# Multi-head graph attention with feed-forward, layer normalisation and message passing

A Trainium2 kernel in raw Bass, and a series of changes to it. Each change is traced through the code, then its result is given.

The kernel processes one graph per batch entry as a software pipeline: `program` runs a prologue, a first iteration, a `Fori` body over the middle entries and two closing iterations, and `now` selects the `"heads"`, `"ahead"` and `"behind"` parts. The attention units follow the order of `UNITS`: two heads of a graph, the output attention of the previous graph, and two more heads. TensorE does matmuls and transposes into eight PSUM banks, ScalarE does exponentials and high-part copies, VectorE does low parts, maxima and statistics, GpSimd does slopes, row scaling and deviations, and the sync engine moves `x` and `out`. All buffers are fixed SBUF tensors and PSUM banks that the iterations reuse. Beside each engine's queue order, only semaphores order the work, also between instructions of one engine, and in the iterations their thresholds are counts computed from the unit number `n` or the graph index.

## The inputs

The reference program's inputs, by name, type and shape:

~~~text
x: float32 [16, 512, 256]
adj: int32 [512, 512]
L0_gnn_W_heads: float32 [4, 256, 256]
L0_gnn_a_heads: float32 [4, 512]
L0_gnn_W_out: float32 [1024, 256]
L0_gnn_a_out: float32 [512]
L0_gnn_w1: float32 [256, 256]
L0_gnn_b1: float32 [256]
L0_gnn_w2: float32 [256, 256]
L0_gnn_b2: float32 [256]
L0_gnn_ln_gamma: float32 [256]
L0_gnn_ln_beta: float32 [256]
L1_gnn_W: float32 [256, 512]
L1_gnn_b: float32 [256]
~~~

## The kernel

This version passes the check below. Parts that the changes do not touch are left out, as marked.

~~~python
from contextlib import ExitStack
import concourse.bass as bass
from concourse import mybir
F32 = mybir.dt.float32
F32R = mybir.dt.float32r
BF16 = mybir.dt.bfloat16
I32 = mybir.dt.int32
ALU = mybir.AluOpType
ACT = mybir.ActivationFunctionType
AX = mybir.AxisListType
P = 128
SLOPE = 0.01
EPS = 1e-5
MASKED = -float(2 ** 100)
OUT = "out"
UNITS = [0, 1, OUT, 2, 3]
TR, GA, OT, AC = (0, 1), (2, 3), (4, 5), (6, 7)
PROLOGUE = [("hT", "ahead", TR), ("feat", "ahead", GA), ("row0", "ahead", GA[:1]), ("proj0", "ahead", (3, 2)),
            ("proj1", "ahead", (3, 2)), ("row1", "ahead", GA[1:])]
ITERATION = [("tr0", "heads", TR + TR), ("featout", "behind", GA[:1]), ("rowout", "behind", GA[1:]),
             ("proj2", "heads", GA), ("tr1", "heads", TR + TR), ("row2", "heads", GA[:1]),
             ("proj3", "heads", (3, 2)), ("trout", "behind", TR + TR), ("row3", "heads", GA[1:]),
             ("tr2", "heads", TR + TR), ("ffn1", "behind", GA), ("tr3", "heads", TR + TR),
             ("hT", "ahead", TR), ("feat", "ahead", GA), ("row0", "ahead", GA[:1]),
             ("ffn2", "behind", (3, 2)), ("proj0", "ahead", (3, 2)), ("h3T", "behind", TR),
             ("proj1", "ahead", (3, 2)), ("row1", "ahead", GA[1:]), ("lin", "behind", GA + GA),
             ("msg", "behind", GA)]
def banks(steps, who):
    at, last = {}, {}
    for step, whose, taken in steps:
        for n, bank in enumerate(taken):
            if whose in who:
                at[step, n] = (bank, last.get(bank))
                last[bank] = (step, n)
    return at
def gnn_kernel(nc, x, adj, W_heads, a_heads, W_out, a_out, w1, b1, w2, b2, ln_gamma, ln_beta, W_msg, b_msg, out):
    NB, N, F = x.shape
    H, _, O = W_heads.shape
    NT, KC, HC = N // P, F // P, H * O // P
    LAST = NB
    def unit(u, i):
        if isinstance(i, int) and i == 0:
            return u
        if isinstance(i, int) and i == NB:
            return len(UNITS) * i - 1
        return len(UNITS) * i - 1 + UNITS.index(u)
    ctx = ExitStack()
    with ctx:
        def sb(name, shape, dt=F32):
            return ctx.enter_context(nc.sbuf_tensor(name, shape, dt))
        def sem(name):
            return ctx.enter_context(nc.semaphore(name))
        def pair(name, shape):
            return sb(name + "_hi", shape, F32R), sb(name + "_lo", shape, F32R)
# ... lines 55 to 74 left out
        hT = pair("hT", [P, KC, N])
        feat = sb("feat", [2 * H, N])
        featrow = sb("featrow", [64, N], F32R)
        f1col = sb("f1col", [P, NT, 2 * H])
# ... lines 79 to 93 left out
        WM = pair("WM", [P, NT, O])
# ... lines 95 to 107 left out
        ps = [ctx.enter_context(nc.psum_tensor(f"bank{k}", [P, 512], F32)) for k in range(8)]
        ld_adj, ld_heads, ld_const, ld_wout, ld_ffn = (sem(k) for k in ("ld_adj", "ld_heads", "ld_const", "ld_wout", "ld_ffn"))
        ids_step = sem("ids_step")
        ids_made = sem("ids_made")
        step = sem("step")
        adj_float = sem("adj_float")
# ... lines 114 to 118 left out
        u_row, u_rowc = sem("u_row"), sem("u_rowc")
        u_q = sem("u_q")
        u_s, u_m = sem("u_s"), sem("u_m")
        u_w, u_l = sem("u_w"), sem("u_l")
        u_e, u_r, u_n = sem("u_e"), sem("u_r"), sem("u_n")
        u_tr, u_hi, u_lo = sem("u_tr"), sem("u_hi"), sem("u_lo")
        u_at = sem("u_at")
        u_E, u_E1, u_y = sem("u_E"), sem("u_E1"), sem("u_y")
        u_yh, u_yl = sem("u_yh"), sem("u_yl")
        ln_sum = [sem(f"ln_sum{k}") for k in range(3)]
        ln_mv = [sem(f"ln_mv{k}") for k in range(3)]
        ln_ve = [sem(f"ln_ve{k}") for k in range(3)]
        ln_rs = [sem(f"ln_rs{k}") for k in range(3)]
        a_x, a_h = sem("a_x"), sem("a_h")
        a_T, a_Th, a_Tl = sem("a_T"), sem("a_Th"), sem("a_Tl")
        a_f, a_fe, a_fh, a_fl = sem("a_f"), sem("a_fe"), sem("a_fh"), sem("a_fl")
        a_c, a_cc, a_cn = sem("a_c"), sem("a_cc"), sem("a_cn")
        w_mm = [sem("w_mm01"), sem("w_mm23")]
        w_hi = [sem("w_hi01"), sem("w_hi23")]
        w_lo = [sem("w_lo01"), sem("w_lo23")]
        acc = sem("acc")
        b_x = sem("b_x")
        b_Wh, b_Wl = sem("b_Wh"), sem("b_Wl")
        b_junk, b_fo, b_fn = sem("b_junk"), sem("b_fo"), sem("b_fn")
        b_fT, b_fTh, b_fTl = sem("b_fT"), sem("b_fTh"), sem("b_fTl")
        b_1, b_r, b_rh, b_rl = sem("b_1"), sem("b_r"), sem("b_rh"), sem("b_rl")
        b_2, b_y = sem("b_2"), sem("b_y")
        b_xb, b_z, b_x2 = sem("b_xb"), sem("b_z"), sem("b_x2")
        b_xd, b_h3 = sem("b_xd"), sem("b_h3")
        b_T, b_Th, b_Tl = sem("b_T"), sem("b_Th"), sem("b_Tl")
        b_l, b_mh, b_ml, b_mi = sem("b_l"), sem("b_mh"), sem("b_ml"), sem("b_mi")
        b_g, b_o, b_out = sem("b_g"), sem("b_o"), sem("b_out")
        ALL = slice(None)
        def cols(k, w=P):
            return slice(k * w, (k + 1) * w)
        def cut(t, *ix):
            return t[0][ix], t[1][ix]
        def f32(ap):
            return ap.bitcast(F32)
        def wait_apart(eng, sem, value):
            if not isinstance(value, int):
                value = eng.snap(value)
                eng.wait_ge(ids_made, 5)
            eng.wait_ge(sem, value)
        def later(value):
            return not isinstance(value, int) or value > 0
        def program(eng, prologue, iteration):
            prologue()
            iteration(0, ("heads", "ahead"))
            with eng.Fori(1, NB - 1) as i:
                iteration(i, ("heads", "ahead", "behind"))
            iteration(NB - 1, ("heads", "behind"))
            iteration(NB, ("behind",))
        BANK = {k: v[0] for steps in (PROLOGUE, ITERATION) for k, v in banks(steps, ("heads", "ahead", "behind")).items()}
        def psum(name, n):
            return ps[BANK[name, n]]
        def wflat(t):
            return t[:, :, :].rearrange("p t o -> p (t o)")
        heads_w = wflat(p).rearrange("p (k h o) -> p k h o", k=KC, h=H)
        wout_w = wflat(p).rearrange("p (k o) -> p k o", k=HC)
        avec = [wflat(x2).rearrange("p (h o) -> p h o", h=2), wflat(y).rearrange("p (h o) -> p h o", h=2)]
        msg_w = xb[:, :, :].rearrange("p (t k) o -> p t (k o)", t=KC)
        relu_y = wflat(y).rearrange("p (k n) -> p k n", k=KC)
        pick_f = yb[0:64, :, :].rearrange("p k n -> p (k n)")[:, 0:5 * P].rearrange("p (s n) -> p s n", s=5)
        def outputs(u):
            return oh if u == OUT else h2[u % 2]
        def scalars(u):
            if u == OUT:
                return fo[:, :, 0], foneg[:, :]
            return f1col[:, :, u], f1neg[:, :, u]
        block = ctx.enter_context(nc.Block())
        @block.sync
        def _(sp):
            def prologue():
                sp.dma_start(wflat(q).bitcast(I32).rearrange("p (t n) -> p t n", t=NT),
                             adj.rearrange("(t p) j -> p t j", p=P)).then_inc(ld_adj, 16)
                sp.dma_start(xa[:, :, :], x[0].rearrange("(t p) f -> p t f", p=P)).then_inc(a_x, 16)
                for h in range(H):
                    sp.dma_start(heads_w[:, :, h, :], W_heads[h].rearrange("(k p) o -> p k o", p=P)).then_inc(ld_heads, 16)
                for k in range(2):
                    sp.dma_start(avec[k], a_heads[2 * k:2 * k + 2, :].partition_broadcast(P)).then_inc(ld_const, 16)
                sp.dma_start(aout[:, :], a_out.partition_broadcast(P)).then_inc(ld_const, 16)
                for dst, src in ((gamma[:, :], ln_gamma), (beta[:, :], ln_beta), (b2row[:, :], b2), (junk[:, 0, :], b_msg)):
                    sp.dma_start(dst, src.partition_broadcast(P)).then_inc(ld_const, 16)
                sp.dma_start(b1col[:, :], b1.rearrange("(k p) -> p k", p=P), allow_slow_non_contiguous=True).then_inc(ld_const, 16)
                sp.dma_start(msg_w, W_msg.rearrange("(t p) n -> p t n", p=P)).then_inc(ld_const, 16)
                sp.wait_ge(heads_taken, 1)
                sp.dma_start(wout_w, W_out.rearrange("(k p) o -> p k o", p=P)).then_inc(ld_wout, 16)
                sp.wait_ge(avec_taken, 1)
                for k, w in enumerate((w1, w2)):
                    sp.dma_start(y[:, KC * k:KC * (k + 1), :], w.rearrange("(k p) o -> p k o", p=P)).then_inc(ld_ffn, 16)
                sp.wait_ge(setT, NT + KC)
            def iteration(i, now):
                if "ahead" in now:
                    sp.wait_ge(a_T, KC * i + KC)
                    sp.dma_start(xa[:, :, :], x[i + 1].rearrange("(t p) f -> p t f", p=P)).then_inc(a_x, 16)
                if "behind" in now:
                    c = i - 1
                    sp.wait_ge(b_out, 16 * c)
                    sp.dma_start(xb[:, :, :], x[c].rearrange("(t p) f -> p t f", p=P)).then_inc(b_x, 16)
                    sp.wait_ge(b_o, 2 * c + 2)
                    sp.dma_start(out[c].rearrange("(t p) f -> p t f", p=P), xb[:, :, :]).then_inc(b_out, 16)
            program(sp, prologue, iteration)
            sp.wait_ge(b_out, 16 * NB)
        @block.tensor
        def _(pe):
            mm, tp = nc.tensor.matmul, nc.tensor.transpose
            place = {"now": None, "at": None}
            def read(name, n, i):
                b, c, nxt = i, (None if i is None else i - 1), (0 if i is None else i + 1)
                if name[:2] == "tr":
                    u = OUT if name == "trout" else int(name[2:])
                    return u_lo, NT * unit(u, i) + n + 1
                if name[:3] == "row":
                    u = OUT if name == "rowout" else int(name[3:])
                    return u_rowc, (unit(u, nxt) if u in (0, 1) else unit(u, i)) + 1
                if name[:4] == "proj":
                    h = int(name[4:])
                    return w_lo[h // 2], 4 * (nxt if h < 2 else b) + 2 * (h % 2) + n + 1
                return {"hT": (a_Tl, lambda: KC * nxt + n + 1), "feat": ((a_fh, a_cc)[n % 2], lambda: nxt + 1),
                        "featout": (b_fTl, lambda: c + 1), "ffn1": (b_r, lambda: KC * c + n + 1),
                        "ffn2": (b_y, lambda: 2 * c + n + 1), "h3T": (b_Tl, lambda: KC * c + n + 1),
                        "lin": (b_mi, lambda: NT * c + n + 1), "msg": (b_o, lambda: 2 * c + n + 1)}[name]
            def bank(i, name, n):
                k, last = place["at"][name, n]
                if last is not None:
                    done, value = read(*last, i)
                    pe.wait_ge(done, value() if callable(value) else value)
                elif i is None:
                    pe.wait_ge(setT_used, NT + KC)
                elif k in TR:
                    if "heads" in place["now"]:
                        pe.wait_ge(a_Tl, KC * i + KC)
                    if not isinstance(i, int) or i > 1:
                        pe.wait_ge(b_Tl, KC * (i - 1))
                else:
                    if "heads" in place["now"]:
                        pe.wait_ge(u_rowc, unit(1, i) + 1)
                        pe.wait_ge(w_lo[0], 4 * i + 4)
                    if not isinstance(i, int) or i > 1:
                        pe.wait_ge(b_mi, NT * (i - 1))
                        pe.wait_ge(b_o, 2 * (i - 1))
                return ps[k]
            def split3(to, lhs, rhs, first, last):
                mm(to, lhs[0], rhs[0], start=first, stop=False, skip_group_check=True)
                mm(to, lhs[0], rhs[1], start=False, stop=False, skip_group_check=True)
                return mm(to, lhs[1], rhs[0], start=False, stop=last, skip_group_check=True)
            def make_hT(i, b):
                pe.wait_ge(a_h, b + 1)
                for k in range(KC):
                    to = bank(i, "hT", k)
                    for t in range(NT):
                        last = tp(to[:, cols(t)], xa[:, t, cols(k)], ident[:, :])
                    last.then_inc(a_T, 1)
            def features(i, b):
                pe.wait_ge(a_Tl, KC * b + KC)
                to = bank(i, "feat", 0)
                for k in range(KC):
                    last = split3(to[0:2 * H, :], cut(Wa, ALL, k), cut(hT, ALL, k), k == 0, k == KC - 1)
                last.then_inc(a_f, 1)
                wait_apart(pe, a_fe, b + 1)
                to = bank(i, "feat", 1)
                for t in range(NT):
                    last = tp(to[:, cols(t, 2 * H)], feat[:, cols(t)], ident[0:2 * H, 0:2 * H])
                last.then_inc(a_c, 1)
            def spread(i, b, u):
                if u == OUT:
                    pe.wait_ge(b_fTl, b + 1)
                    pe.wait_ge(b_fTh, b + 1)
                    to = bank(i, "rowout", 0)
                    mm(to[:, :], pick[:, 0, :], forow[:, :], start=True, stop=True).then_inc(u_row, 1)
                else:
                    pe.wait_ge(a_fl, b + 1)
                    pe.wait_ge(a_fh, b + 1)
                    to = bank(i, f"row{u}", 0)
                    mm(to[:, :], pick[:, 1 + u, :], featrow[:, :], start=True, stop=True).then_inc(u_row, 1)
            def project(i, b, h):
                for half in range(2):
                    to = bank(i, f"proj{h}", half)
                    for tt in range(2):
                        for k in range(KC):
                            last = split3(to[:, cols(tt, O)], cut(hT, ALL, k, cols(2 * half + tt)),
                                          cut(Wp, ALL, k, cols(h, O)), k == 0 and tt == 0, k == KC - 1)
                    last.then_inc(w_mm[h // 2], 1)
            def transposes(i, u):
                n = unit(u, i)
                pe.wait_ge(u_n, NT * n + NT)
                for jt in range(NT):
                    to = bank(i, f"tr{u}", jt)
                    for t in range(NT):
                        last = tp(to[:, cols(t)], p[:, t, cols(jt)], ident[:, :])
                    last.then_inc(u_tr, 1)
            def attention(i, b, u):
# ... lines 312 to 316 left out
                for jt in range(NT):
                    pe.wait_ge(u_lo, NT * n + jt + 1)
                    for ot in range(KC):
                        if jt == 0 and later(n):
                            pe.wait_ge(u_y, KC * (n - 1) + ot + 1)
                        val = cut(WM, ALL, jt, cols(ot)) if u == OUT else cut(Wh, ALL, u % 2, jt, cols(ot))
                        last = split3(ps[OT[ot]][:, :], val, cut(pT, ALL, jt), jt == 0, jt == NT - 1)
                    last.then_inc(u_at, 1)
            def out_project(n, h, b):
                pe.wait_ge(u_yl, KC * n + KC)
                for half in range(2):
                    if h == 0 and later(b):
                        pe.wait_ge(b_fo, b)
                    for tt in range(2):
                        for k in range(KC):
                            last = split3(ps[AC[half]][:, cols(tt, O)], cut(h2[h % 2], ALL, k, cols(2 * half + tt)),
                                          cut(Wo, ALL, KC * h + k), h == 0 and k == 0 and tt == 0,
                                          h == H - 1 and k == KC - 1)
                last.then_inc(acc, 1)
            def out_features(i, c):
                pe.wait_ge(b_fo, c + 1)
                to = bank(i, "featout", 0)
                for t in range(NT):
                    last = tp(to[0:2, cols(t)], fo[:, t, :], ident[:, :])
                last.then_inc(b_fT, 1)
            def ffn_up(i, c):
                pe.wait_ge(u_yl, KC * unit(OUT, i) + KC)
                for dt in range(KC):
                    to = bank(i, "ffn1", dt)
                    for k in range(KC):
                        last = split3(to[:, :], cut(F1, ALL, k, cols(dt)), cut(oh, ALL, k), k == 0, k == KC - 1)
                    last.then_inc(b_1, 1)
            def ffn_down(i, c):
                pe.wait_ge(b_rl, KC * c + KC)
                for half in range(2):
                    to = bank(i, "ffn2", half)
                    for tt in range(2):
                        t = 2 * half + tt
# ... lines 355 to 361 left out
            def make_h3T(i, c):
                pe.wait_ge(b_h3, c + 1)
                for k in range(KC):
                    to = bank(i, "h3T", k)
                    for t in range(NT):
                        last = tp(to[:, cols(t)], y[:, t, cols(k)], ident[:, :])
                    last.then_inc(b_T, 1)
            def messages(i, c):
                pe.wait_ge(b_Tl, KC * c + KC)
                for t in range(NT):
                    to = bank(i, "lin", t)
                    for k in range(KC):
                        last = split3(to[:, :], cut(oh, ALL, k, cols(t)), cut(WmT, ALL, k), k == 0, k == KC - 1)
                    last.then_inc(b_l, 1)
            def gather(i, c):
                pe.wait_ge(b_ml, NT * c + NT)
                for half in range(2):
                    to = bank(i, "msg", half)
                    for tt in range(2):
                        for jt in range(NT):
                            last = split3(to[:, cols(tt, O)], cut(adjT, ALL, jt, cols(2 * half + tt)), cut(WM, ALL, jt),
                                          jt == 0 and tt == 0, jt == NT - 1)
                    last.then_inc(b_g, 1)
            def prologue():
                pe.wait_ge(ids_made, 3)
                pe.wait_ge(adj_float, 1)
                for jt in range(NT):
# ... lines 389 to 394 left out
                for k in range(KC):
                    pe.wait_ge(setT_used, NT - 1 + k)
                    for half in range(2):
                        for ot in range(KC):
                            last = tp(ps[k][:, half * O + ot * P:half * O + (ot + 1) * P],
                                      msg_w[:, ot, half * F + k * P:half * F + (k + 1) * P], ident[:, :])
                    last.then_inc(setT, 1)
                pe.wait_ge(weights_set, 1)
# ... lines 403 to 464 left out
        def _(act):
            def copy(out_ap, in_ap):
                return nc.scalar.activation(out_ap, in_ap, ACT.Copy)
            def split_hT(b):
                if later(b):
                    act.wait_ge(w_mm[1], 4 * b)
                for k in range(KC):
                    act.wait_ge(a_T, KC * b + k + 1)
                    nc.scalar.activation(hT[0][:, k, :], psum("hT", k)[:, :], ACT.Relu).then_inc(a_Th, 1)
            def feature_rows(b, last_unit):
                act.wait_ge(a_f, b + 1)
                if later(b):
                    act.wait_ge(a_c, b)
                    act.wait_ge(a_fl, b)
                copy(feat[:, :], psum("feat", 0)[0:2 * H, :]).then_inc(a_fe, 1)
                if later(b):
                    act.wait_ge(u_row, last_unit + 1)
                copy(featrow[0:2 * H, :], psum("feat", 0)[0:2 * H, :]).then_inc(a_fh, 1)
                act.wait_ge(a_c, b + 1)
                if later(b):
                    act.wait_ge(u_m, last_unit + 1)
                    act.wait_ge(a_cn, b)
                copy(f1col[:, :, :], psum("feat", 1)[:, 0:2 * H * NT].rearrange("p (t h) -> p t h", t=NT)).then_inc(a_cc, 1)
            def row_copy(n, u):
                act.wait_ge(u_row, n + 1)
                if later(n):
                    act.wait_ge(u_q, NT * n)
                copy(row[:, :], psum("rowout" if u == OUT else f"row{u}", 0)[:, :]).then_inc(u_rowc, 1)
            def values(b, h, user):
                if user is not None:
                    act.wait_ge(u_at, NT * user + NT)
                for half in range(2):
                    act.wait_ge(w_mm[h // 2], 4 * b + 2 * (h % 2) + half + 1)
                    copy(Wh[0][:, h % 2, cols(half, 2), :],
                         psum(f"proj{h}", half)[:, :].rearrange("p (t o) -> p t o", t=2)).then_inc(w_hi[h // 2], 1)
            def exps(n):
                act.wait_ge(u_m, n + 1)
                if later(n):
                    act.wait_ge(u_r, n)
                for t in range(NT):
                    act.wait_ge(u_l, NT * n + t + 1)
                    nc.scalar.activation(p[:, t, :], q[:, t, :], ACT.Exp, bias=nb[:, t:t + 1],
                                         accum_out=rsum[:, t:t + 1]).then_inc(u_e, 1)
            def prob_hi(n, u):
                for jt in range(NT):
                    act.wait_ge(u_tr, NT * n + jt + 1)
                    if later(n):
                        act.wait_ge(u_at, NT * (n - 1) + jt + 1)
                    copy(pT[0][:, jt, :], psum(f"tr{u}", jt)[:, :]).then_inc(u_hi, 1)
            def elu_exp(n):
                act.wait_ge(u_at, NT * n + NT)
                for ot in range(KC):
                    if later(n):
                        act.wait_ge(u_yl, KC * (n - 1) + ot + 1)
                    nc.scalar.activation(yb[:, ot, :], ps[OT[ot]][:, :], ACT.Exp).then_inc(u_E, 1)
            def out_values(c):
                act.wait_ge(acc, 4 * c + 4)
                if later(c):
                    act.wait_ge(b_g, 2 * c)
                for half in range(2):
                    copy(WM[0][:, cols(half, 2), :],
                         ps[AC[half]][:, :].rearrange("p (t o) -> p t o", t=2)).then_inc(b_Wh, 1)
            def out_rows(c, n):
                act.wait_ge(b_fT, c + 1)
                if later(c):
                    act.wait_ge(u_row, n)
                copy(forow[0:2, :], psum("featout", 0)[0:2, :]).then_inc(b_fTh, 1)
            def ffn_relu(c):
                if later(c):
                    act.wait_ge(b_T, KC * c)
                for dt in range(KC):
                    act.wait_ge(b_1, KC * c + dt + 1)
                    nc.scalar.activation(relu_y[:, dt, :], psum("ffn1", dt)[:, :], ACT.Relu,
                                         bias=b1col[:, dt:dt + 1]).then_inc(b_r, 1)
            def split_h3T(c):
                act.wait_ge(b_2, 2 * c + 2)
                for k in range(KC):
                    act.wait_ge(b_T, KC * c + k + 1)
                    nc.scalar.activation(oh[0][:, k, :], psum("h3T", k)[:, :], ACT.Relu).then_inc(b_Th, 1)
            def message_hi(c, n):
                act.wait_ge(u_at, NT * n + NT)
                for t in range(NT):
                    act.wait_ge(b_l, NT * c + t + 1)
                    copy(WM[0][:, t, :], psum("lin", t)[:, O:2 * O]).then_inc(b_mh, 1)
            def prologue():
                act.wait_ge(ld_const, 16 * 9)
                split_hT(0)
                act.wait_ge(ids_made, 5)
                feature_rows(0, None)
                row_copy(0, 0)
                values(0, 0, None)
                exps(0)
                values(0, 1, None)
                row_copy(1, 1)
# ... lines 559 to 599 left out
                if heads:
                    elu_exp(unit(3, i))
                if ahead:
                    values(b + 1, 0, unit(2, i))
                    exps(unit(0, i + 1))
                if behind:
                    split_h3T(c)
                if ahead:
                    values(b + 1, 1, unit(3, i))
                    row_copy(unit(1, i + 1), 1)
                if behind:
                    message_hi(c, unit(OUT, i))
            program(act, prologue, iteration)
        @block.vector
        def _(dve):
            tt, ts, stt = nc.vector.tensor_tensor, nc.vector.tensor_scalar, nc.vector.scalar_tensor_tensor
            def statistics(k, src, b):
                for t in range(NT):
                    last = nc.vector.bn_stats(stats[k][:, t, :], src[:, t, :])
                last.then_inc(ln_sum[k], 1)
                wait_apart(dve, ln_sum[k], b + 1)
                for t in range(NT):
                    last = nc.vector.bn_aggr(mv[k][:, t, :], stats[k][:, t, :])
                last.then_inc(ln_mv[k], 1)
            def normalise(k, to, src, b, done):
                dve.wait_ge(ln_rs[k], b + 1)
                for t in range(NT):
                    last = ts(to[:, t, :], src[:, t, :], mv[k][:, t, 0:1], rstd[k][:, t:t + 1], ALU.subtract, ALU.mult)
                last.then_inc(done, 1)
            def lo_hT(b):
                for k in range(KC):
                    dve.wait_ge(a_Th, KC * b + k + 1)
                    stt(hT[1][:, k, :], psum("hT", k)[:, :], 0.0, f32(hT[0][:, k, :]), ALU.max, ALU.subtract)\
                        .then_inc(a_Tl, 1)
            def feature_lo(b, last_unit):
                dve.wait_ge(a_fe, b + 1)
                dve.wait_ge(a_fh, b + 1)
                tt(featrow[32:32 + 2 * H, :], feat[:, :], f32(featrow[0:2 * H, :]), ALU.subtract).then_inc(a_fl, 1)
                dve.wait_ge(a_cc, b + 1)
                if later(b):
                    dve.wait_ge(u_w, NT * last_unit + NT)
                ts(f1neg[:, :, :], f1col[:, :, 0:H], -(1.0 - SLOPE), None, ALU.mult).then_inc(a_cn, 1)
            def masked(n, u):
                dve.wait_ge(u_rowc, n + 1)
                if later(n):
                    wait_apart(dve, u_e, NT * n)
                for t in range(NT):
                    nc.vector.tensor_tensor_reduce(out=q[:, t, :], in0=mask[:, t, :], in1=row[:, :], scale=1.0, scalar=-3e38,
                                                   op0=ALU.add, op1=ALU.max, accum_out=g[:, t:t + 1]).then_inc(u_q, 1)
                dve.wait_ge(u_q, NT * n + NT)
                f1, _ = scalars(u)
                tt(s[:, :], g[:, :], f1, ALU.add).then_inc(u_s, 1)
                dve.wait_ge(u_s, 2 * n + 1)
                stt(m[:, :], s[:, :], SLOPE, s[:, :], ALU.mult, ALU.max).then_inc(u_s, 1)
                dve.wait_ge(u_s, 2 * n + 2)
                tt(nb[:, :], f1, m[:, :], ALU.subtract).then_inc(u_m, 1)
            def leaky(n):
                for t in range(NT):
                    dve.wait_ge(u_w, NT * n + t + 1)
                    tt(q[:, t, :], q[:, t, :], p[:, t, :], ALU.max).then_inc(u_l, 1)
            def inverse(n):
                dve.wait_ge(u_e, NT * n + NT)
                if later(n):
                    dve.wait_ge(u_n, NT * n)
                nc.vector.reciprocal(rinv[:, :], rsum[:, :]).then_inc(u_r, 1)
            def prob_lo(n, u):
                for jt in range(NT):
                    dve.wait_ge(u_hi, NT * n + jt + 1)
                    tt(pT[1][:, jt, :], psum(f"tr{u}", jt)[:, :], f32(pT[0][:, jt, :]), ALU.subtract).then_inc(u_lo, 1)
            def elu(n):
                for ot in range(KC):
                    dve.wait_ge(u_E1, KC * n + ot + 1)
                    stt(yb[:, ot, :], yb[:, ot, :], 0.0, ps[OT[ot]][:, :], ALU.min, ALU.max).then_inc(u_y, 1)
            def values_lo(b, h):
                for half in range(2):
                    dve.wait_ge(w_hi[h // 2], 4 * b + 2 * (h % 2) + half + 1)
                    tt(Wh[1][:, h % 2, cols(half, 2), :], psum(f"proj{h}", half)[:, :].rearrange("p (t o) -> p t o", t=2),
                       f32(Wh[0][:, h % 2, cols(half, 2), :]), ALU.subtract).then_inc(w_lo[h // 2], 1)
# ... lines 678 to 688 left out
                            dve.wait_ge(b_junk, 7 * c + k - 1)
                        last = nc.vector.tensor_tensor_reduce(
                            out=junk[:, j, :], in0=ps[AC[t // 2]][:, cols(t % 2, O)], in1=aout[:, cols(j, O)],
                            scale=1.0, scalar=0.0, op0=ALU.mult, op1=ALU.add, accum_out=fo[:, t, j:j + 1])
                        last.then_inc(b_junk if k < 7 else b_fo, 1)
                dve.wait_ge(b_fo, c + 1)
                ts(foneg[:, :], fo[:, :, 0], -(1.0 - SLOPE), None, ALU.mult).then_inc(b_fn, 1)
            def out_rows_lo(c):
                dve.wait_ge(b_fTh, c + 1)
                tt(forow[32:34, :], psum("featout", 0)[0:2, :], f32(forow[0:2, :]), ALU.subtract).then_inc(b_fTl, 1)
            def ffn_bias(c):
                dve.wait_ge(b_rl, KC * c + KC)
                for half in range(2):
                    dve.wait_ge(b_2, 2 * c + half + 1)
                    for t2 in range(2):
                        last = tt(y[:, 2 * half + t2, :], psum("ffn2", half)[:, cols(t2, O)], b2row[:, :], ALU.add)
                    last.then_inc(b_y, 1)
                dve.wait_ge(b_y, 2 * c + 2)
                statistics(1, y, c)
            def new_x(c):
                dve.wait_ge(ln_mv[1], c + 1)
                for t in range(NT):
                    last = stt(y[:, t, :], y[:, t, :], mv[1][:, t, 0:1], gamma[:, :], ALU.subtract, ALU.mult)
                last.then_inc(b_z, 1)
                dve.wait_ge(b_z, c + 1)
                dve.wait_ge(ln_rs[1], c + 1)
                dve.wait_ge(b_xb, c + 1)
                for t in range(NT):
                    last = stt(x2[:, t, :], y[:, t, :], rstd[1][:, t:t + 1], xb[:, t, :], ALU.mult, ALU.add)
                last.then_inc(b_x2, 1)
                dve.wait_ge(b_x2, c + 1)
                statistics(2, x2, c)
            def lo_h3T(c):
                for k in range(KC):
                    dve.wait_ge(b_Th, KC * c + k + 1)
                    stt(oh[1][:, k, :], psum("h3T", k)[:, :], 0.0, f32(oh[0][:, k, :]), ALU.max, ALU.subtract)\
                        .then_inc(b_Tl, 1)
            def message_lo(c):
                dve.wait_ge(b_xd, c + 1)
                for t in range(NT):
                    dve.wait_ge(b_mh, NT * c + t + 1)
                    tt(WM[1][:, t, :], psum("lin", t)[:, O:2 * O], f32(WM[0][:, t, :]), ALU.subtract).then_inc(b_ml, 1)
                    stt(xb[:, t, :], psum("lin", t)[:, 0:O], deg[:, t:t + 1], xb[:, t, :], ALU.mult, ALU.add)\
                        .then_inc(b_mi, 1)
            def result(c):
                for half in range(2):
                    dve.wait_ge(b_g, 2 * c + half + 1)
                    dve.wait_ge(b_mi, NT * c + 2 * half + 2)
                    tt(xb[:, cols(half, 2), :], psum("msg", half)[:, :].rearrange("p (t o) -> p t o", t=2),
                       xb[:, cols(half, 2), :], ALU.add).then_inc(b_o, 1)
            def prologue():
                steps = [0]
                def link(ins):
                    steps[0] += 1
                    ins.then_inc(step, 1)
                    dve.wait_ge(step, steps[0])
                def split(to, src):
                    link(nc.vector.tensor_copy(to[0], src))
                    return tt(to[1], src, f32(to[0]), ALU.subtract)
# ... lines 748 to 846 left out
                    elu(unit(3, i))
                if ahead:
                    leaky(unit(0, i + 1))
                    values_lo(b + 1, 0)
                    inverse(unit(0, i + 1))
                if behind:
                    new_x(c)
                    normalise(2, y, x2, c, b_h3)
                    lo_h3T(c)
                if ahead:
                    values_lo(b + 1, 1)
                    masked(unit(1, i + 1), 1)
                if behind:
                    message_lo(c)
                    result(c)
            program(dve, prologue, iteration)
        @block.gpsimd
        def _(pool):
            tt, ts = nc.gpsimd.tensor_tensor, nc.gpsimd.tensor_scalar
            def deviation(k, b):
                wait_apart(pool, ln_mv[k], b + 1)
                ts(ve[k][:, :], mv[k][:, :, 1], 1.0, EPS, ALU.mult, ALU.add).then_inc(ln_ve[k], 1)
                pool.wait_ge(ln_ve[k], b + 1)
                tt(rstd[k][:, :], ve[k][:, :], rsq[:, :], ALU.pow).then_inc(ln_rs[k], 1)
            def other_slope(n, u):
                if later(n):
                    pool.wait_ge(u_tr, NT * n)
                _, f1n = scalars(u)
                for t in range(NT):
                    wait_apart(pool, u_q, NT * n + t + 1)
                    ts(p[:, t, :], q[:, t, :], SLOPE, f1n[:, t:t + 1], ALU.mult, ALU.add).then_inc(u_w, 1)
            def normalise_rows(n):
                wait_apart(pool, u_r, n + 1)
                for t in range(NT):
                    ts(p[:, t, :], p[:, t, :], rinv[:, t:t + 1], 1.0, ALU.mult, ALU.mult).then_inc(u_n, 1)
            def elu_parts(n, u, free):
                for ot in range(KC):
                    wait_apart(pool, u_E, KC * n + ot + 1)
                    ts(yb[:, ot, :], yb[:, ot, :], 1.0, -1.0, ALU.mult, ALU.add).then_inc(u_E1, 1)
                if free is not None:
                    pool.wait_ge(*free)
                to = outputs(u)
                for ot in range(KC):
                    wait_apart(pool, u_y, KC * n + ot + 1)
                    ts(to[0][:, ot, :], yb[:, ot, :], 1.0, 1.0, ALU.mult, ALU.mult).then_inc(u_yh, 1)
                for ot in range(KC):
                    pool.wait_ge(u_yh, KC * n + ot + 1)
                    tt(to[1][:, ot, :], yb[:, ot, :], f32(to[0][:, ot, :]), ALU.subtract).then_inc(u_yl, 1)
            def head_free(b, h):
                count = 4 * b + h - 1
                return (acc, count) if later(count) else None
            def relu_parts(c):
                if later(c):
                    pool.wait_ge(b_2, 2 * c)
                for dt in range(KC):
                    wait_apart(pool, b_r, KC * c + dt + 1)
                    ts(r[0][:, dt, :], relu_y[:, dt, :], 1.0, 1.0, ALU.mult, ALU.mult).then_inc(b_rh, 1)
                for dt in range(KC):
                    pool.wait_ge(b_rh, KC * c + dt + 1)
                    tt(r[1][:, dt, :], relu_y[:, dt, :], f32(r[0][:, dt, :]), ALU.subtract).then_inc(b_rl, 1)
            def add_beta(c):
                pool.wait_ge(b_x, 16 * c + 16)
                for t in range(NT):
                    last = tt(xb[:, t, :], xb[:, t, :], beta[:, :], ALU.add)
                last.then_inc(b_xb, 1)
            def add_degree_bias(c):
                pool.wait_ge(b_x2, c + 1)
                tt(xb[:, :, :], x2[:, :, :], degb[:, :, :], ALU.add).then_inc(b_xd, 1)
            def prologue():
                nc.gpsimd.memset(ident[:, :], 0.0).then_inc(ids_step, 1)
                nc.gpsimd.memset(pick_f, 0.0).then_inc(ids_step, 1)
                nc.gpsimd.memset(rsq[:, :], -0.5)
                pool.wait_ge(ids_step, 2)
                nc.gpsimd.affine_select(out=ident[:, :], in_=ident[:, :], compare_op=ALU.not_equal, fill=1.0, base=0,
                                        pattern=[[-1, P]], channel_multiplier=1).then_inc(ids_made, 1)
                for k, shift in enumerate((0, 32)):
                    nc.gpsimd.affine_select(out=pick_f[:, 0, :], in_=pick_f[:, 0, :], compare_op=ALU.not_equal, fill=1.0,
                                            base=-(1 + shift), pattern=[[0, P]], channel_multiplier=1)
                    nc.gpsimd.affine_select(out=pick_f[:, 1:5, :], in_=pick_f[:, 1:5, :], compare_op=ALU.not_equal, fill=1.0,
                                            base=-(H + shift), pattern=[[-1, H], [0, P]], channel_multiplier=1).then_inc(ids_step, 1)
                    pool.wait_ge(ids_step, 3 + k)
                wait_apart(pool, ids_made, 1)
                ts(ident_r[:, :], ident[:, :], 1.0, 1.0, ALU.mult, ALU.mult).then_inc(ids_made, 1)
                ts(pick[:, :, :], pick_f, 1.0, 1.0, ALU.mult, ALU.mult).then_inc(ids_made, 1)
                nc.gpsimd.memset(featrow[:, :].bitcast(F32), 0.0).then_inc(ids_made, 1)
                nc.gpsimd.memset(forow[:, :].bitcast(F32), 0.0).then_inc(ids_made, 1)
                pool.wait_ge(ids_made, 5)
                deviation(0, 0)
                other_slope(0, 0)
                normalise_rows(0)
            def iteration(i, now):
                heads, ahead, behind = ("heads" in now), ("ahead" in now), ("behind" in now)
                b, c = i, i - 1
                if heads:
                    other_slope(unit(1, i), 1)
                    normalise_rows(unit(1, i))
                    elu_parts(unit(0, i), 0, head_free(b, 0))
                if behind:
                    add_beta(c)
                    pool.wait_ge(b_fn, c + 1)
                    other_slope(unit(OUT, i), OUT)
                    normalise_rows(unit(OUT, i))
# ... lines 949 to 963 left out
                if ahead:
                    pool.wait_ge(a_cn, b + 2)
                    other_slope(unit(0, i + 1), 0)
                if behind:
# ... lines 968 to 972 left out
                if behind:
                    add_degree_bias(c)
                    deviation(2, c)
            program(pool, prologue, iteration)
_INS = ["x", "adj", "L0_gnn_W_heads", "L0_gnn_a_heads", "L0_gnn_W_out", "L0_gnn_a_out", "L0_gnn_w1", "L0_gnn_b1",
        "L0_gnn_w2", "L0_gnn_b2", "L0_gnn_ln_gamma", "L0_gnn_ln_beta", "L1_gnn_W", "L1_gnn_b"]
def kernel(**inputs):
# ... lines 980 to 985 left out
    for name in _INS:
        a = _np.ascontiguousarray(inputs[name])
        arrays[f"in_{name}"] = a
        args.append(nc.dram_tensor(f"in_{name}", a.shape, _mybir.dt.from_np(a.dtype), kind="ExternalInput").ap())
    shape = arrays["in_x"].shape
    args.append(nc.dram_tensor("out_0", shape, _mybir.dt.float32, kind="ExternalOutput").ap())
# ... lines 992 to 995 left out
~~~

## The check

Each version is built for the chip and then run in the instruction-level simulator with its race detector on. The run must end, and the outputs must be finite and agree with the reference within bounds. A version can fail by a data race (a PSUM bank conflict among them), a semaphore race, a deadlock, NaN or inf, wrong values, a read of memory that it has not written, or a refusal by the build. The simulator fills memory that was never written with NaN and refuses most reads of bytes that still belong to an earlier tile.

## Change 1, to the kernel above

~~~diff
--- before.py
+++ after.py
@@ -881,7 +881,7 @@
                     ts(p[:, t, :], p[:, t, :], rinv[:, t:t + 1], 1.0, ALU.mult, ALU.mult).then_inc(u_n, 1)
             def elu_parts(n, u, free):
                 for ot in range(KC):
-                    wait_apart(pool, u_E, KC * n + ot + 1)
+                    pool.wait_ge(u_E, KC * n + ot + 1)
                     ts(yb[:, ot, :], yb[:, ot, :], 1.0, -1.0, ALU.mult, ALU.add).then_inc(u_E1, 1)
                 if free is not None:
                     pool.wait_ge(*free)
~~~

The change replaces `wait_apart` with a plain `pool.wait_ge` for `u_E` in `elu_parts`, so the loop-dependent threshold is neither snapped nor preceded by the wait on `ids_made`. Two things are to be checked: whether the unsnapped `KC * n + ot + 1` gives the right threshold inside the `Fori` body, and whether each `ts` on `yb[:, ot, :]` still starts only after `elu_exp` has written that slice.

`wait_apart` snaps the value and waits for `ids_made` only when the value is not an `int`, so both steps existed only in the `Fori` body. There `unit(0, i)` is 5i - 1, one more than `unit(3, i - 1)`, which is 5i - 2. The expression depends on `i`, which keeps its value through a trip, and `pool.wait_ge(u_yh, KC * n + ot + 1)` in the same function already waits on the same unsnapped expression. `ids_made` gets its five increments in the GpSimd prologue, which itself waits for 5, so the dropped wait held nothing back. The threshold is the same number.

`elu_exp(n)` writes `yb[:, ot, :]` on ScalarE and each write carries `.then_inc(u_E, 1)`, so a unit adds KC = 2. ScalarE's queue is strict FIFO, so 2n + ot + 1 is reached when slice `ot` of unit n has been written, and the `ts` starts after that. ScalarE rewrites the slice only after `u_yl` has counted the GpSimd `tt` that reads it last. Both places hold.

Verdict: it passes the check.

Result: the version passed the check.

## Change 2, on top of change 1

~~~diff
--- before.py
+++ after.py
@@ -155,11 +155,6 @@
             return t[0][ix], t[1][ix]
         def f32(ap):
             return ap.bitcast(F32)
-        def wait_apart(eng, sem, value):
-            if not isinstance(value, int):
-                value = eng.snap(value)
-                eng.wait_ge(ids_made, 5)
-            eng.wait_ge(sem, value)
         def later(value):
             return not isinstance(value, int) or value > 0
         def program(eng, prologue, iteration):
@@ -276,7 +271,7 @@
                 for k in range(KC):
                     last = split3(to[0:2 * H, :], cut(Wa, ALL, k), cut(hT, ALL, k), k == 0, k == KC - 1)
                 last.then_inc(a_f, 1)
-                wait_apart(pe, a_fe, b + 1)
+                pe.wait_ge(a_fe, b + 1)
                 to = bank(i, "feat", 1)
                 for t in range(NT):
                     last = tp(to[:, cols(t, 2 * H)], feat[:, cols(t)], ident[0:2 * H, 0:2 * H])
@@ -617,7 +612,7 @@
                 for t in range(NT):
                     last = nc.vector.bn_stats(stats[k][:, t, :], src[:, t, :])
                 last.then_inc(ln_sum[k], 1)
-                wait_apart(dve, ln_sum[k], b + 1)
+                dve.wait_ge(ln_sum[k], b + 1)
                 for t in range(NT):
                     last = nc.vector.bn_aggr(mv[k][:, t, :], stats[k][:, t, :])
                 last.then_inc(ln_mv[k], 1)
@@ -642,7 +637,7 @@
             def masked(n, u):
                 dve.wait_ge(u_rowc, n + 1)
                 if later(n):
-                    wait_apart(dve, u_e, NT * n)
+                    dve.wait_ge(u_e, NT * n)
                 for t in range(NT):
                     nc.vector.tensor_tensor_reduce(out=q[:, t, :], in0=mask[:, t, :], in1=row[:, :], scale=1.0, scalar=-3e38,
                                                    op0=ALU.add, op1=ALU.max, accum_out=g[:, t:t + 1]).then_inc(u_q, 1)
@@ -706,7 +701,6 @@
                 dve.wait_ge(b_y, 2 * c + 2)
                 statistics(1, y, c)
             def new_x(c):
-                dve.wait_ge(ln_mv[1], c + 1)
                 for t in range(NT):
                     last = stt(y[:, t, :], y[:, t, :], mv[1][:, t, 0:1], gamma[:, :], ALU.subtract, ALU.mult)
                 last.then_inc(b_z, 1)
@@ -864,7 +858,7 @@
         def _(pool):
             tt, ts = nc.gpsimd.tensor_tensor, nc.gpsimd.tensor_scalar
             def deviation(k, b):
-                wait_apart(pool, ln_mv[k], b + 1)
+                pool.wait_ge(ln_mv[k], b + 1)
                 ts(ve[k][:, :], mv[k][:, :, 1], 1.0, EPS, ALU.mult, ALU.add).then_inc(ln_ve[k], 1)
                 pool.wait_ge(ln_ve[k], b + 1)
                 tt(rstd[k][:, :], ve[k][:, :], rsq[:, :], ALU.pow).then_inc(ln_rs[k], 1)
@@ -873,10 +867,10 @@
                     pool.wait_ge(u_tr, NT * n)
                 _, f1n = scalars(u)
                 for t in range(NT):
-                    wait_apart(pool, u_q, NT * n + t + 1)
+                    pool.wait_ge(u_q, NT * n + t + 1)
                     ts(p[:, t, :], q[:, t, :], SLOPE, f1n[:, t:t + 1], ALU.mult, ALU.add).then_inc(u_w, 1)
             def normalise_rows(n):
-                wait_apart(pool, u_r, n + 1)
+                pool.wait_ge(u_r, n + 1)
                 for t in range(NT):
                     ts(p[:, t, :], p[:, t, :], rinv[:, t:t + 1], 1.0, ALU.mult, ALU.mult).then_inc(u_n, 1)
             def elu_parts(n, u, free):
@@ -887,7 +881,7 @@
                     pool.wait_ge(*free)
                 to = outputs(u)
                 for ot in range(KC):
-                    wait_apart(pool, u_y, KC * n + ot + 1)
+                    pool.wait_ge(u_y, KC * n + ot + 1)
                     ts(to[0][:, ot, :], yb[:, ot, :], 1.0, 1.0, ALU.mult, ALU.mult).then_inc(u_yh, 1)
                 for ot in range(KC):
                     pool.wait_ge(u_yh, KC * n + ot + 1)
@@ -899,7 +893,7 @@
                 if later(c):
                     pool.wait_ge(b_2, 2 * c)
                 for dt in range(KC):
-                    wait_apart(pool, b_r, KC * c + dt + 1)
+                    pool.wait_ge(b_r, KC * c + dt + 1)
                     ts(r[0][:, dt, :], relu_y[:, dt, :], 1.0, 1.0, ALU.mult, ALU.mult).then_inc(b_rh, 1)
                 for dt in range(KC):
                     pool.wait_ge(b_rh, KC * c + dt + 1)
@@ -925,7 +919,7 @@
                     nc.gpsimd.affine_select(out=pick_f[:, 1:5, :], in_=pick_f[:, 1:5, :], compare_op=ALU.not_equal, fill=1.0,
                                             base=-(H + shift), pattern=[[-1, H], [0, P]], channel_multiplier=1).then_inc(ids_step, 1)
                     pool.wait_ge(ids_step, 3 + k)
-                wait_apart(pool, ids_made, 1)
+                pool.wait_ge(ids_made, 1)
                 ts(ident_r[:, :], ident[:, :], 1.0, 1.0, ALU.mult, ALU.mult).then_inc(ids_made, 1)
                 ts(pick[:, :, :], pick_f, 1.0, 1.0, ALU.mult, ALU.mult).then_inc(ids_made, 1)
                 nc.gpsimd.memset(featrow[:, :].bitcast(F32), 0.0).then_inc(ids_made, 1)
~~~

The change deletes `wait_apart`, turns all its callers into plain `wait_ge` calls, and removes the wait on `ln_mv[1]` at the head of `new_x`. Two things are to be checked: whether every former caller's unsnapped threshold is right inside the `Fori` body, and whether `new_x` reads `mv[1]` only after `bn_aggr` has written it in every iteration, the last included.

The converted waits on `a_fe`, `ln_sum[k]`, `u_e`, `ln_mv[k]`, `u_q`, `u_r`, `u_y` and `b_r` pass expressions in `i`, which is fixed for a trip; `pool.wait_ge(ln_ve[k], b + 1)` already waits that way. The dropped `ids_made` wait never ran in `iteration(0, ...)`, where values are ints, and the call on `ids_made` itself passed the int 1. The thresholds hold.

`statistics(1, y, c)` waits on `ln_sum[1]` for its fourth `bn_stats`, then issues four `bn_aggr` into `mv[1]`; only the fourth increments `ln_mv[1]`. `new_x` now opens with an `stt` reading `mv[1][:, 0, 0:1]` and no wait. In `iteration(NB, ("behind",))` the `elu`, `leaky`, `values_lo` and `inverse` calls printed before `new_x(c)` are skipped. `ln_rs[1]`, which follows `ln_mv[1]` through `deviation`, is awaited only after this loop.

The Trainium skill's VectorE page denies that queue order makes a same-engine read-after-write safe. It reports one intervening instruction as enough on a chip, and three intervene here, so the detector's rule is what breaks: `mv[1]` is read unsynchronised.

Verdict: it fails with a data race.

Result: the version failed with a data race.

~~~text
RaceCondition: Single-core race (core 0)
READ(mv1) without proper synchronization with prior op WRITE(mv1) which is DVE instruction #3198, but this READ is only synchronized with DVE instructions through #3197.
Prior Instruction I-4276 : DVE BNStatsAggregate wait:S[ln_sum1]>=16 out=[dt.float32@mv1_set:[[8, 128], [1, 2]]] in=[dt.float32@stats1_set:[[24, 128], [1, 6]]] 
Current Instruction I-4280 : DVE TensorScalarPtr out=[dt.float32@y_set:[[1024, 128], [1, 256]]] in=[dt.float32@y_set:[[1024, 128], [1, 256]], dt.float32@mv1_set:[[8, 128], [1, 1]], dt.float32@gamma_set:[[256, 128], [1, 256]]] op0=AluOpType.subtract reverse0=False op1=AluOpType.mult reverse1=False apply_transpose=False is_tensor_scalar_addr=False is_scalar_tensor_tensor=True is_tensor_tensor_scan=False negate_second_output=False 
~~~

## Change 3, to the kernel above

~~~diff
--- before.py
+++ after.py
@@ -642,7 +642,7 @@
             def masked(n, u):
                 dve.wait_ge(u_rowc, n + 1)
                 if later(n):
-                    wait_apart(dve, u_e, NT * n)
+                    dve.wait_ge(u_e, NT * n)
                 for t in range(NT):
                     nc.vector.tensor_tensor_reduce(out=q[:, t, :], in0=mask[:, t, :], in1=row[:, :], scale=1.0, scalar=-3e38,
                                                    op0=ALU.add, op1=ALU.max, accum_out=g[:, t:t + 1]).then_inc(u_q, 1)
~~~

The change replaces `wait_apart` with a plain `dve.wait_ge` for `u_e` in `masked`, dropping the snap of `NT * n` and the wait on `ids_made`. Two things are to be checked: whether `q` is overwritten only after the previous unit's `exps` have read it, and whether the waits on `u_rowc` and `u_e`, now adjacent with loop-dependent values, each keep their own threshold inside the `Fori` body.

`q` is written by `masked(n)`, read by `other_slope` on GpSimd, rewritten by `leaky` and read by `exps`. `leaky` waits for `u_w` from `other_slope`, and `exps` waits for `u_l` from `leaky`, so `exps` is the last reader. It increments `u_e` once per row block, NT = 4 per unit, and so `u_e >= 4n` says that units 0 to n - 1 have finished with `q`. The new line keeps that `NT * n`. The dropped `ids_made` wait covered `ident`, `ident_r`, `pick`, `featrow` and `forow`, none of which `masked` touches; VectorE's writes of `featrow` and `forow` wait for `a_fh` and `b_fTh` from ScalarE, whose prologue waits for `ids_made` at 5.

`u_rowc` gets one increment per unit from `row_copy`, so its threshold is n + 1, while that of `u_e` is 4n: two semaphores and two values, both expressions in `i`, which does not change within a trip. VectorE already takes such adjacent pairs unsnapped in `result`: `dve.wait_ge(b_g, 2 * c + half + 1)` directly before `dve.wait_ge(b_mi, NT * c + 2 * half + 2)`. Each wait keeps its own threshold, and `q` and `row` are both ready when the reduction starts.

Verdict: it passes the check.

Result: the version passed the check.

## Change 4, to the kernel above

~~~diff
--- before.py
+++ after.py
@@ -617,7 +617,7 @@
                 for t in range(NT):
                     last = nc.vector.bn_stats(stats[k][:, t, :], src[:, t, :])
                 last.then_inc(ln_sum[k], 1)
-                wait_apart(dve, ln_sum[k], b + 1)
+                dve.wait_ge(ln_sum[k], b + 1)
                 for t in range(NT):
                     last = nc.vector.bn_aggr(mv[k][:, t, :], stats[k][:, t, :])
                 last.then_inc(ln_mv[k], 1)
~~~

The change replaces `wait_apart` with a plain `dve.wait_ge` for `ln_sum[k]` in `statistics`, dropping the snap of `b + 1` and the wait on `ids_made`. Two things are to be checked: whether `bn_aggr` reads `stats[k]` only after every `bn_stats` of that call has completed, and whether the unsnapped `b + 1` is the right threshold for each `k` inside the `Fori` body.

`statistics` issues NT = 4 `bn_stats`, one into each `stats[k][:, t, :]`, and only the fourth carries `.then_inc(ln_sum[k], 1)`. VectorE's queue is strict FIFO and the increment fires when that instruction completes, so the count stands for all four. `dve.wait_ge(ln_sum[k], b + 1)` remains in front of the first `bn_aggr`, and the loop below reads `stats[k]` only after it. The removed `ids_made` wait belonged to the identity, selection and row buffers, not to `stats` or `mv`.

`ln_sum` is a list of three semaphores, and each call of `statistics(k, ...)` adds exactly one to its own. For k = 1 and k = 2 the printed calls pass `c`, starting at 0, so call number c + 1 waits for c + 1. For every k the argument is the number that `wait_apart` received, now left as an expression in `i`, which is constant during a trip. `dve.wait_ge(ln_mv[1], c + 1)` and `dve.wait_ge(ln_rs[k], b + 1)` already wait on that form in the `Fori` body. The thresholds stay right, and `bn_aggr` reads finished statistics.

Verdict: it passes the check.

Result: the version passed the check.

## Change 5, to the kernel above

~~~diff
--- before.py
+++ after.py
@@ -864,7 +864,7 @@
         def _(pool):
             tt, ts = nc.gpsimd.tensor_tensor, nc.gpsimd.tensor_scalar
             def deviation(k, b):
-                wait_apart(pool, ln_mv[k], b + 1)
+                pool.wait_ge(ln_mv[k], b + 1)
                 ts(ve[k][:, :], mv[k][:, :, 1], 1.0, EPS, ALU.mult, ALU.add).then_inc(ln_ve[k], 1)
                 pool.wait_ge(ln_ve[k], b + 1)
                 tt(rstd[k][:, :], ve[k][:, :], rsq[:, :], ALU.pow).then_inc(ln_rs[k], 1)
@@ -873,10 +873,10 @@
                     pool.wait_ge(u_tr, NT * n)
                 _, f1n = scalars(u)
                 for t in range(NT):
-                    wait_apart(pool, u_q, NT * n + t + 1)
+                    pool.wait_ge(u_q, NT * n + t + 1)
                     ts(p[:, t, :], q[:, t, :], SLOPE, f1n[:, t:t + 1], ALU.mult, ALU.add).then_inc(u_w, 1)
             def normalise_rows(n):
-                wait_apart(pool, u_r, n + 1)
+                pool.wait_ge(u_r, n + 1)
                 for t in range(NT):
                     ts(p[:, t, :], p[:, t, :], rinv[:, t:t + 1], 1.0, ALU.mult, ALU.mult).then_inc(u_n, 1)
             def elu_parts(n, u, free):
~~~

The change replaces `wait_apart` with plain `pool.wait_ge` calls in `deviation`, `other_slope` and `normalise_rows`, on `ln_mv[k]`, `u_q` and `u_r`. Two things are to be checked: whether the unsnapped thresholds are right inside the `Fori` body, where `deviation` waits on `ln_mv[k]` and `ln_ve[k]` for the same `b + 1`, and whether `other_slope` and `normalise_rows` start only after `q` and `rinv` are written.

`deviation` now waits `ln_mv[k] >= b + 1` and later `ln_ve[k] >= b + 1`. These are different semaphores: VectorE's fourth `bn_aggr` raises the first, and the `ts` between the two waits raises the second, once per call each. Equal numbers therefore cannot stand in for one another. All the values are expressions in `i`, fixed for a trip, and the wait on `ln_ve[k]` was already unsnapped. The GpSimd prologue itself waits for `ids_made` at 5, so dropping that wait from the body opens nothing.

`masked` increments `u_q` once per row block, NT = 4 per unit, so `NT * n + t + 1` is reached when `q[:, t, :]` of unit n is written. `pool.wait_ge(u_tr, NT * n)` still keeps `p` until unit n - 1 has been transposed. `inverse` increments `u_r` once per unit after writing `rinv`, and only after `dve.wait_ge(u_e, NT * n + NT)`. Hence `u_r >= n + 1` means that `rinv` and all four exponentiated blocks of `p` exist. `other_slope` and `normalise_rows` both read finished data.

Verdict: it passes the check.

Result: the version passed the check.
